# A change to a kernel

A Trainium2 kernel in raw Bass. Each change is traced through the code before it is run; then its result is given, and at the end why.

## The inputs

The reference program's inputs, by name, type and shape:

~~~text
x: float32 [6250, 256]
src: int32 [100000]
dst: int32 [100000]
edge_attr_64: float32 [100000, 64]
L0_gnn_W1: float32 [64, 256]
L0_gnn_b1: float32 [256]
L0_gnn_W2: float32 [256, 256]
L0_gnn_b2: float32 [256]
L0_gnn_U1: float32 [512, 256]
L0_gnn_c1: float32 [256]
L0_gnn_U2: float32 [256, 256]
L0_gnn_c2: float32 [256]
L0_ffn_gate_w: float32 [256, 8]
L0_ffn_gate_b: float32 [8]
L0_ffn_W1: float32 [8, 256, 512]
L0_ffn_b1: float32 [8, 512]
L0_ffn_W2: float32 [8, 512, 256]
L0_ffn_b2: float32 [8, 256]
~~~

## The kernel

This version passes the check below. Parts that the changes do not touch are left out, as marked.

~~~python
import concourse.bass as bass
import numpy as np
from concourse import mybir
from contextlib import ExitStack
F32 = mybir.dt.float32
F32R = mybir.dt.float32r
F16 = mybir.dt.float16
I32 = mybir.dt.int32
ALU = mybir.AluOpType
ACT = mybir.ActivationFunctionType
AX = mybir.AxisListType
P = 128
N_NODES = 6250
N_EDGES = 100000
D = 256
DC = D // P
NRBF = 64
NT = -(-N_NODES // P)
NPAD = NT * P
SUP = 512
ST = SUP // P
NS = -(-N_EDGES // SUP)
EPAD = NS * SUP
HALF_S = NS // 2
WIN = 64
PACK = 1 << 13
AW = NPAD + WIN
GT = 7
NG = NT // GT
GN = GT * P
GH = GN // 2
NE = 8
H = 512
HC = H // P
XB = 512
XT = XB // P
LIST = NPAD + XB
MOST = -(-NPAD // XB)
# ... lines 39 to 46 stand in the diff
class Alloc:
    def __init__(self, nc, ctx, stage):
        self.nc, self.ctx, self.stage = nc, ctx, stage
    def sb(self, name, shape, dt=F32):
        return self.ctx.enter_context(self.nc.sbuf_tensor(f"{self.stage}_{name}", shape, dt))
    def ps(self, name, shape):
        return self.ctx.enter_context(self.nc.psum_tensor(f"{self.stage}_{name}", shape, F32))
    def sem(self, name):
        return self.ctx.enter_context(self.nc.semaphore(f"{self.stage}_{name}"))
# ... lines 56 to 61 left out
def normalise(nc, node, aggr, x, scaled_h, dst_rows, seg_scratch, seg_table):
    with ExitStack() as ctx:
# ... lines 64 to 67 left out
        mv = [a.sb(f"mean_var{i}", [P, GT, nc.vector.BN_AGGR_DIM]) for i in range(3)]
# ... lines 69 to 71 left out
        shift = [a.sb(f"shift{i}", [P, GT]) for i in range(3)]
        rows = a.sb("dst_rows", [HALF_S, 2, SUP], I32)
# ... lines 74 to 78 left out
        zeros = a.sb("zeros", [1, NS])
        upto = a.sb("upto", [1, NS])
        table = a.sb("table", [1, NS, 4], I32)
        x_in = [a.sem(f"x_in{i}") for i in range(NG)]
        h_out = [a.sem(f"h_out{i}") for i in range(3)]
        h_ready = a.sem("h_ready")
        rows_in = a.sem("rows_in")
# ... lines 86 to 90 left out
        step = a.sem("vector_step")
# ... lines 92 to 95 left out
        x_v = x.rearrange("(g t p) d -> g p t d", p=P, t=GT)
        h_v = scaled_h.rearrange("(g t p) d -> g p t d", p=P, t=GT)
        block = ctx.enter_context(nc.Block())
        @block.gpsimd
        def _(pool):
            nc.gpsimd.iota(node[:], pattern=[[1, AW]], base=0, channel_multiplier=0,
                           allow_small_or_imprecise_dtypes=True).then_inc(start_made, 1)
            nc.gpsimd.memset(aggr[:], 0.0).then_inc(start_made, 1)
            pool.wait_ge(start_made, 2)
            pool.wait_ge(span_ready, 1)
            pool.dma_start(seg_scratch.rearrange("(a p) c -> p a c", a=2), span_i[:]).then_inc(span_out, 16)
            pool.wait_ge(span_out, 16)
            pool.dma_start(flat[:], seg_scratch.rearrange("(o s) c -> o s c", o=1)).then_inc(flat_in, 16)
            pool.wait_ge(table_ready, 1)
            pool.dma_start(seg_table, table[:]).then_inc(table_out, 16)
            pool.wait_ge(table_out, 16)
        @block.sync
        def _(sp):
            sp.dma_start(rows[:], dst_rows).then_inc(rows_in, 16)
            for g in range(NG):
                sp.dma_start(xin[g][:], x_v[g]).then_inc(x_in[g], 16)
        @block.scalar
        def _(act):
            def root(g):
                act.wait_ge(var_ready, g + 1)
                nc.scalar.activation(std[g % 3][:], var[g % 3][:], ACT.Sqrt).then_inc(std_ready, 1)
            root(0)
            root(1)
            for g in range(NG):
                act.wait_ge(scales_ready, g + 1)
                if g >= 3:
                    act.wait_ge(h_out[g % 3], 16 * (g // 3))
                for t in range(GT):
                    last = nc.scalar.activation(hout[g % 3][:, t, :], xin[g][:, t, :], ACT.Identity,
                                                bias=shift[g % 3][:, t:t + 1], scale=rstd[g % 3][:, t:t + 1])
                last.then_inc(h_ready, 1)
                if g + 2 < NG:
                    root(g + 2)
                act.wait_ge(h_ready, g + 1)
                act.dma_start(h_v[g], hout[g % 3][:]).then_inc(h_out[g % 3], 16)
            for i in range(3):
                act.wait_ge(h_out[i], 16 * ((NG + 2 - i) // 3))
        @block.vector
        def _(dve):
            n = [0]
            def link(ins):
                n[0] += 1
                ins.then_inc(step, 1)
                dve.wait_ge(step, n[0])
            def spans():
                dve.wait_ge(rows_in, 16)
# ... lines 147 to 153 left out
            def window_table():
# ... lines 155 to 164 left out
                nc.vector.tensor_copy(table[:, :, 2], upto[:]).then_inc(table_ready, 1)
# ... lines 166 to 199 left out
def edges(nc, node, aggr, rbf, src_cols, dst_cols, scaled_h, seg_table, w1, b1, w2, b2):
    with ExitStack() as ctx:
# ... lines 202 to 243 left out
        rows_in = [a.sem(f"rows_in{i}") for i in range(4)]
# ... lines 245 to 250 left out
        sum_done = a.sem("sum_done")
# ... lines 252 to 257 left out
        block = ctx.enter_context(nc.Block())
        NCONST = 9
        @block.sync
        def _(sp):
            sp.dma_start(src[:], src_cols).then_inc(src_in, 16)
            sp.dma_start(w1f[0:NRBF, :], w1).then_inc(consts_in, 16)
            sp.dma_start(w1f[NRBF:P, :], w1).then_inc(consts_in, 16)
            sp.dma_start(w2f[:], w2.rearrange("(c p) n -> p c n", p=P)).then_inc(consts_in, 16)
            sp.dma_start(b1c[:], b1).then_inc(consts_in, 16)
            sp.dma_start(b2f[0:1, :], b2).then_inc(consts_in, 16)
            sp.dma_start(b2f[32:33, :], b2).then_inc(consts_in, 16)
            sp.dma_start(dst[:], dst_cols).then_inc(consts_in, 16)
            sp.dma_start(table[:], seg_table).then_inc(consts_in, 16)
            sp.dma_start(starts[:], seg_table[0].partition_broadcast(P)).then_inc(consts_in, 16)
            def load(q, u, first):
                if not first:
                    sp.wait_ge(x_split, 2 * q - 2)
                cols = bass.ds(q * (2 * SUP), 2 * SUP)
                sp.dma_start(xr[u][0:NRBF, :], rbf[:, cols]).then_inc(x_in[u], 16)
                sp.dma_start(xr[u][NRBF:P, :], rbf[:, cols]).then_inc(x_in[u], 16)
            load(0, 0, True)
            load(1, 1, True)
            with sp.Fori(1, NS // 4) as i:
                for u in range(2):
                    load(i * 2 + u, u, False)
        @block.gpsimd
        def _(pool):
            nc.gpsimd.memset(b2parts[:].bitcast(F32), 0.0).then_inc(parts_zero, 1)
            pool.wait_ge(src_in, 16)
            def gather(k, u, first):
                if not first:
                    pool.wait_ge(msg_done, k - 3)
                nc.gpsimd.tensor_copy(idx[u][:], src[:, bass.ds(k * ST, ST)]).then_inc(idx_copied, 1)
                pool.wait_ge(idx_copied, k + 1)
                pool.sem_inc(idx_seen, 1)
                for t in range(ST):
                    nc.gpsimd.indirect_dma_start(
                        out=ghs[u][:, t, :], out_offset=None, in_=scaled_h,
                        in_offset=bass.IndirectOffsetOnAxis(ap=idx[u][:, t:t + 1], axis=0),
                    ).then_inc(rows_in[u], 16)
            for k in range(4):
                gather(k, k, True)
            with pool.Fori(1, NS // 4) as i:
                for u in range(4):
                    gather(i * 4 + u, u, False)
        @block.scalar
        def _(act):
# ... lines 305 to 327 left out
            def round_x(k, u, first, loaded):
# ... lines 329 to 331 left out
                part = xr[(u // 2) % 2][:, (u % 2) * SUP:(u % 2 + 1) * SUP]
                nc.scalar.activation(xs[u % 2][:], part, ACT.Copy).then_inc(xhi_done, 1)
            def step(k, u, start, loaded):
# ... lines 335 to 354 left out
        def _(dve):
            n = [0]
            def chain(ins):
                n[0] += 1
                ins.then_inc(prep, 1)
                dve.wait_ge(prep, n[0])
# ... lines 361 to 376 left out
            def split_x(k, u):
                dve.wait_ge(xhi_done, k + 1)
                part = xr[(u // 2) % 2][:, (u % 2) * SUP:(u % 2 + 1) * SUP]
                nc.vector.tensor_tensor(xs[u % 2][NRBF:P, :], part[NRBF:P, :], xs[u % 2][NRBF:P, :].bitcast(F32),
                                        ALU.subtract).then_inc(x_split, 1)
            def lo(k, u, first):
# ... lines 383 to 385 left out
                nc.vector.tensor_tensor(hlo[u % 2][:], hid[u % 2][:], hhi[u % 2][:].bitcast(F32),
                                        ALU.subtract).then_inc(lo_done, 1)
            def message(k, u, filled):
                dve.wait_ge(tanh_done, k + 1)
                dve.wait_ge(rows_in[u], filled)
                nc.vector.scalar_tensor_tensor(out=msg[u % 2][:], in0=msg[u % 2][:], scalar=1.0,
                                               in1=ghs[u][:].rearrange("p t d -> p (t d)"),
                                               op0=ALU.add, op1=ALU.mult).then_inc(msg_done, 1)
            def low_msg(k, u, first):
# ... lines 395 to 397 left out
                nc.vector.tensor_tensor(mlo[u][:], msg[u % 2][:], mhi[u][:], ALU.subtract).then_inc(mlo_done, 1)
# ... lines 399 to 402 left out
            def onehot(k, u, first):
                if not first:
                    dve.wait_ge(sum_done, k - 1)
                compare(oh[u % 2][:], k, 0).then_inc(onehot_done, 1)
            def add(k, u, first, word):
                w0 = nc.s_assert_within(word - word // PACK * PACK, 0, NPAD - 1,
                                        skip_runtime_bounds_check_because="it is a node")
                dve.wait_ge(sum_done, k + 1)
                if not first:
                    dve.wait_ge(sum_added, k)
                part = aggr[:, :, bass.ds(w0, WIN)]
                nc.vector.tensor_tensor(part, part, pg[u % 2][:, :, 0:WIN], ALU.add).then_inc(sum_added, 1)
                extra(k, u, word)
            def extra(k, u, word):
                with dve.If(word >= PACK):
                    w0 = entry(dve, table, k, 1)
                    before = entry(dve, table, k, 2)
                    with dve.Fori(0, word // PACK) as j:
# ... lines 421 to 428 left out
                        dve.wait_ge(extra_sum, before + j + 1)
                        part = aggr[:, :, bass.ds(start, WIN)]
                        nc.vector.tensor_tensor(part, part, pg[u % 2][:, :, 0:WIN], ALU.add)\
                            .then_inc(extra_added, 1)
                        dve.wait_ge(extra_added, before + j + 1)
            def step(k, u, start, filled, ahead=True):
# ... lines 435 to 467 left out
        def _(pe):
# ... lines 469 to 494 left out
            def segment(k, u, one_hot):
                for c in range(DC):
                    for t in range(ST):
                        part = slice(t * D + c * P, t * D + (c + 1) * P)
# ... lines 499 to 502 left out
            def window(k, u, first):
# ... lines 504 to 507 left out
                segment(k, u, oh[u % 2]).then_inc(sum_done, 1)
            def extra(k, u, word):
                with pe.If(word >= PACK):
                    before = entry(pe, table, k, 2)
                    with pe.Fori(0, word // PACK) as j:
                        pe.wait_ge(extra_onehot, before + j + 1)
                        segment(k, u, ohx).then_inc(extra_sum, 1)
                    pe.wait_ge(extra_added, before + word // PACK)
            def step(k, u, start):
# ... lines 517 to 527 left out
            with pe.Fori(2, NS // 4) as i:
                for u in range(4):
                    step(i * 4 + u, u, 8)
            layer2(NS - 1, (NS - 1) % 4, False)
            for k in range(NS - 3, NS):
# ... lines 533 to 544 stand in the diff
        c1c = a.sb("c1", [P, DC])
        c2r = a.sb("c2", [P, D])
        gb = a.sb("gate_b", [P, NE])
# ... lines 548 to 551 left out
        xg = [a.sb(f"x{i}", [P, GT, D]) for i in range(2)]
        hg = [a.sb(f"h{i}", [P, GT, D]) for i in range(2)]
# ... lines 554 to 560 stand in the diff
        var = a.sb("var", [P, GT])
        guess = a.sb("guess", [P, GT], I32)
# ... lines 563 to 565 left out
        prob = a.sb("prob", [P, GT, NE])
# ... lines 567 to 569 left out
        rank = a.sb("rank", [P, GT, NE])
        first = a.sb("first", [P, GT, NE])
        second = a.sb("second", [P, GT, NE])
# ... lines 573 to 578 stand in the diff
        pt = a.ps("pt", [P, 2, 512])
        pz = a.ps("pz", [P, 2, 512])
        pu = a.ps("pu", [P, 4, 512])
        plogit = pu[:, 3, 256:256 + GT * NE].rearrange("p (t e) -> p t e", e=NE)
        pplace = pu[:, 3, 320:320 + GT * NE]
        ptotal = pu[:, 3, 384:384 + NE]
# ... lines 585 to 591 stand in the diff
        turned = a.sem("turned")
        copied = a.sem("copied")
# ... lines 594 to 612 left out
        router_links = a.sem("router_links")
        route_links = a.sem("route_links")
        block = ctx.enter_context(nc.Block())
        NCONST = 6
        LOOPS = NG // 2
        def rows(ap, g):
            return ap[bass.ds(g * GN, GN), :].rearrange("(t p) d -> p t d", p=P)
        @block.sync
        def _(sp):
            sp.dma_start(u1f[:], u1.rearrange("(c p) n -> p c n", p=P)).then_inc(consts_in, 16)
            sp.dma_start(u2f[:], u2.rearrange("(c p) n -> p c n", p=P)).then_inc(consts_in, 16)
            sp.dma_start(gw[:], gate_w.rearrange("(c p) n -> p c n", p=P)).then_inc(consts_in, 16)
            sp.dma_start(c1c[:], c1).then_inc(consts_in, 16)
            sp.dma_start(c2r[:], c2.partition_broadcast(P)).then_inc(consts_in, 16)
            sp.dma_start(gb[:], gate_b.partition_broadcast(P)).then_inc(consts_in, 16)
            def load(g, u, early):
                if not early:
                    sp.wait_ge(base_links, g * 2 - 3)
# ... lines 631 to 646 stand in the diff
            with sp.Fori(1, LOOPS - 1) as i:
                for u in range(2):
                    load(i * 2 + u + 2, u, False)
                    store(i * 2 + u, u)
# ... lines 651 to 657 stand in the diff
        def _(pool):
            nc.gpsimd.memset(ident[:], 0.0).then_inc(mask_zero, 1)
# ... lines 660 to 666 stand in the diff
            nc.gpsimd.affine_select(out=below[:], in_=below[:], compare_op=ALU.is_gt, fill=0.0, base=0,
                                    pattern=[[1, P]], channel_multiplier=-1).then_inc(masks, 1)
            nc.gpsimd.affine_select(out=lower[:], in_=lower[:], compare_op=ALU.is_gt, fill=0.0, base=0,
                                    pattern=[[1, NE], [-1, NE]], channel_multiplier=0).then_inc(masks, 1)
            def scatter(g, u):
                pool.wait_ge(slots_done, g + 1)
                pool.sem_inc(slots_seen, 1)
                for t in range(GT):
                    for index in (ia[u], ib[u]):
                        nc.gpsimd.indirect_dma_start(
                            out=lists, out_offset=bass.IndirectOffsetOnAxis(ap=index[:, t:t + 1], axis=0),
                            in_=f[u][:, t, :], in_offset=None).then_inc(f_sent[u], 16)
# ... lines 679 to 682 left out
            pool.wait_ge(f_sent[0], 16 * 2 * GT * ((NG + 1) // 2))
            pool.wait_ge(f_sent[1], 16 * 2 * GT * (NG // 2))
# ... lines 685 to 691 left out
        def _(act):
# ... lines 693 to 704 left out
            def step(k, u):
# ... lines 706 to 717 left out
                if at_f:
                    act.wait_ge(shift_done, k)
                    nc.scalar.activation(prob[:], logit[:], ACT.Exp).then_inc(exp_done, 1)
# ... lines 721 to 730 left out
        def _(pe):
            mm = nc.tensor.matmul
            pe.wait_ge(consts_in, 16 * NCONST)
            pe.wait_ge(masks, 5)
# ... lines 735 to 780 left out
            def step(k, u, next_loaded):
# ... lines 782 to 825 left out
        def _(dve):
            dve.wait_ge(consts_in, 16 * NCONST)
            nc.vector.tensor_scalar(u1f[:, 0:DC, :], u1f[:, 0:DC, :], 1 / H_SCALE, None, ALU.mult)
# ... lines 829 to 834 stand in the diff
            def linker(sem, g, per_group):
                n = [0]
                def link(ins):
                    n[0] += 1
                    assert n[0] <= per_group
                    ins.then_inc(sem, 1)
                    dve.wait_ge(sem, g * per_group + n[0])
                return link
            def base(g, u, loaded):
# ... lines 844 to 857 left out
            def norm(g, u, before):
# ... lines 859 to 871 left out
                for _ in range(3):
                    link(nc.vector.tensor_tensor(half[:], rstd[:], rstd[:], ALU.mult))
                    link(nc.vector.tensor_tensor(half[:], half[:], var[:], ALU.mult))
                    link(nc.vector.tensor_scalar(half[:], half[:], -0.5, 1.5, ALU.mult, ALU.add))
                    link(nc.vector.tensor_tensor(rstd[:], rstd[:], half[:], ALU.mult))
# ... lines 877 to 883 stand in the diff
                link = linker(shift_links, g, 2)
                dve.wait_ge(logit_done, g + 1)
                link(nc.vector.tensor_tensor(logit[:], plogit, gb[:].unsqueeze(1).broadcast_to([P, GT, NE]),
                                             ALU.add))
# ... lines 888 to 895 stand in the diff
                link(nc.vector.reciprocal(top[:], top[:]))
                link(nc.vector.tensor_tensor(prob[:], prob[:], top[:].unsqueeze(2).broadcast_to([P, GT, NE]),
                                             ALU.mult))
                other = prob[:].unsqueeze(2).broadcast_to(wide)
# ... lines 900 to 902 left out
                link(nc.vector.tensor_tensor(ties[:], ties[:], lower[:].unsqueeze(1).broadcast_to(wide), ALU.mult))
                link(nc.vector.tensor_tensor(beats[:], beats[:], ties[:], ALU.add))
                link(nc.vector.tensor_reduce(rank[:], beats[:], AX.X, ALU.add))
# ... lines 906 to 916 stand in the diff
                link(nc.vector.tensor_tensor(place[:], pplace.rearrange("p (t e) -> p t e", e=NE),
                                             fill[:].unsqueeze(1).broadcast_to([P, GT, NE]), ALU.add))
                nc.vector.tensor_tensor(fill[:], fill[:], ptotal, ALU.add)
                nc.vector.tensor_tensor(first[:], first[:], place[:], ALU.mult)
# ... lines 921 to 929 stand in the diff
            def step(k, u, before, next_loaded):
                fixed = isinstance(k, int)
                if not fixed or k >= 1:
                    shift(k - 1)
# ... lines 934 to 940 stand in the diff
                    route(k - 1, 1 - u)
                if not fixed or k < NG - 1:
                    base(k + 1, 1 - u, next_loaded)
            base(0, 0, 32)
            step(0, 0, 0, 32)
            step(1, 1, 0, 64)
            with dve.Fori(1, LOOPS) as i:
                for u in range(2):
# ... lines 949 to 956 stand in the diff
        count_i = a.sb("count_i", [P, NE], I32)
        blocks_i = a.sb("blocks_i", [P, NE], I32)
        blocks_f = a.sb("blocks_f", [P, NE])
# ... lines 960 to 969 stand in the diff
        w1hi = [a.sb(f"w1hi{i}", [P, DC, H], F32R) for i in range(2)]
        w1lo = [a.sb(f"w1lo{i}", [P, DC, H], F32R) for i in range(2)]
        w2hi = [a.sb(f"w2hi{i}", [P, HC, D], F32R) for i in range(2)]
# ... lines 973 to 979 stand in the diff
        yt = a.sb("yt", [P, DC, XB])
        y = a.sb("y", [P, XT, D])
        px = a.ps("px", [P, 2, 512])
        pt = px[:].rearrange("p b n -> p (b n)").rearrange("p (c n) -> p c n", c=DC)
        py = px[:].rearrange("p b n -> p (b n)").rearrange("p (t d) -> p t d", d=D)
        p1 = a.ps("p1", [P, HC, XB])
        p2 = a.ps("p2", [P, DC, XB])
        consts_in = a.sem("consts_in")
# ... lines 988 to 994 stand in the diff
        w_split = a.sem("w_split")
        rows_in = a.sem("rows_in")
        turned = a.sem("turned")
        xhi_done = a.sem("xhi_done")
        xlo_done = a.sem("xlo_done")
# ... lines 1000 to 1002 left out
        glo_done = a.sem("glo_done")
# ... lines 1004 to 1006 left out
        y_done = a.sem("y_done")
        y_seen = a.sem("y_seen")
# ... lines 1009 to 1015 stand in the diff
            return eng.value_load(table[0:1, bass.ds(e, 1), column:column + 1].rearrange("o s c -> o (s c)"),
                                  min_val=0, max_val=most)
        def blocks_of(eng, e):
            word = entry(eng, e, 0, ALL * LISTED + MOST)
            before = nc.s_assert_within(word // LISTED, 0, ALL, skip_runtime_bounds_check_because=WHY)
            blocks = nc.s_assert_within(word & (LISTED - 1), 0, MOST,
                                        skip_runtime_bounds_check_because="NPAD rows fill MOST blocks")
            return blocks, before
        def each_block(eng, blocks, before, body):
            with eng.If(blocks > 0):
                with eng.Fori(0, blocks) as q:
                    m = nc.s_assert_within(before + q, 0, ALL - 1, skip_runtime_bounds_check_because=WHY)
                    body(m, q)
        def all_blocks(eng):
            blocks, before = blocks_of(eng, NE - 1)
# ... lines 1031 to 1035 left out
        def _(sp):
            def tail(e, u):
                row = entry(sp, e, 1, NPAD)
                out = lists[bass.ds(row + e * LIST, XB), :].rearrange("(t p) d -> p t d", p=P)
# ... lines 1040 to 1045 stand in the diff
            sp.wait_ge(table_done, 1)
            for e in range(2):
                tail(e, e)
            with sp.Fori(0, NE // 2) as i:
                for u in range(2):
                    e = i * 2 + u
                    blocks, before = blocks_of(sp, e)
# ... lines 1053 to 1057 left out
            for u in range(2):
                sp.wait_ge(tails_out[u], 16 * (NE // 2 + 1))
        @block.gpsimd
        def _(pool):
            nc.gpsimd.memset(zeros[:], 0.0).then_inc(zero_done, 1)
            nc.gpsimd.memset(ident[:], 0.0).then_inc(ident_done, 1)
            pool.wait_ge(ident_done, 1)
# ... lines 1065 to 1101 stand in the diff
            store(all_blocks(pool))
        @block.scalar
        def _(act):
# ... lines 1105 to 1111 left out
            act.dma_start(b1c[:], b1).then_inc(consts_in, 16)
            act.dma_start(b2c[:], b2).then_inc(consts_in, 16)
# ... lines 1114 to 1120 left out
            def body(m, e):
                for j in range(HC):
                    act.wait_ge(l1_done, m * HC + j + 1)
                    act.wait_ge(glo_done, m * HC + 1)
                    nc.scalar.activation(g[:, j, :], p1[:, j, :], ACT.Gelu, bias=column(b1c, e, j))\
                        .then_inc(gelu_done, 1)
                round_x(m + 1)
                act.wait_ge(l2_done, m + 2)
                for c in range(DC):
                    last = nc.scalar.activation(yt[:, c, :], p2[:, c, :], ACT.Identity, bias=column(b2c, e, c))
                last.then_inc(yt_done, 1)
# ... lines 1132 to 1141 left out
        def _(dve):
            n = [0]
            def chain(ins):
                n[0] += 1
                ins.then_inc(prep, 1)
                dve.wait_ge(prep, n[0])
# ... lines 1148 to 1154 left out
            chain(nc.vector.tensor_copy(blocks_i[:], blocks_f[:]))
            chain(nc.vector.tensor_scalar(blocks_i[:], blocks_i[:], XB.bit_length() - 1, None,
# ... lines 1157 to 1169 stand in the diff
                dve.wait_ge(w_in[u], loaded)
                nc.vector.tensor_copy(w1hi[u][:], w1f[u][:])
                nc.vector.tensor_copy(w2hi[u][:], w2f[u][:]).then_inc(split_step, 1)
                dve.wait_ge(split_step, step)
# ... lines 1174 to 1176 left out
            def x_low(m):
                dve.wait_ge(xhi_done, m + 1)
                nc.vector.tensor_tensor(xlo[:], pt, xhi[:].bitcast(F32), ALU.subtract).then_inc(xlo_done, 1)
# ... lines 1180 to 1187 stand in the diff
                    dve.wait_ge(ghi_done, m * HC + j + 1)
                    nc.vector.tensor_tensor(glo[:, j, :], g[:, j, :], ghi[:, j, :].bitcast(F32), ALU.subtract)\
# ... lines 1190 to 1196 stand in the diff
                    e = i * 2 + u
# ... lines 1198 to 1204 stand in the diff
            mm = nc.tensor.matmul
            pe.sem_inc(turned, 1)
# ... lines 1207 to 1209 left out
            def turn(m):
                pe.wait_ge(rows_in, m * 16 + 16)
                if not isinstance(m, int):
                    pe.wait_ge(y_done, m)
# ... lines 1214 to 1224 left out
            def body(m, u):
                pe.wait_ge(xlo_done, m + 2)
                for j in range(HC):
                    for c in range(DC):
                        hi, lo = (w[u][:, c, j * P:(j + 1) * P] for w in (w1hi, w1lo))
                        mm(p1[:, j, :], hi, xhi[:, c, :], start=c == 0, stop=False)
                        mm(p1[:, j, :], hi, xlo[:, c, :], start=False, stop=False)
                        last = mm(p1[:, j, :], lo, xhi[:, c, :], start=False, stop=c == DC - 1)
                    last.then_inc(l1_done, 1)
                turn(m + 1)
                pe.wait_ge(yt_done, m + 1)
                for j in range(HC):
                    if j == HC - 1:
                        pe.wait_ge(xlo_done, m + 3)
                        turn_back(m)
                    pe.wait_ge(glo_done, m * HC + j + 2)
                    for c in range(DC):
                        hi, lo = (w[u][:, j, c * P:(c + 1) * P] for w in (w2hi, w2lo))
                        mm(p2[:, c, :], hi, ghi[:, j, :], start=j == 0, stop=False)
                        mm(p2[:, c, :], hi, glo[:, j, :], start=False, stop=False)
                        last = mm(p2[:, c, :], lo, ghi[:, j, :], start=False, stop=j == HC - 1)
                last.then_inc(l2_done, 1)
            turn(0)
            with pe.Fori(0, NE // 2) as i:
                for u in range(2):
                    e = i * 2 + u
                    blocks, before = blocks_of(pe, e)
                    pe.wait_ge(w_split, e + 1)
                    each_block(pe, blocks, before, lambda m, q: body(m, u))
            total = all_blocks(pe)
            pe.wait_ge(yt_done, total + 1)
# ... lines 1256 to 1336 stand in the diff
    v = {name: np.asarray(a) for name, a in inputs.items()}
    def padded(a, rows, value=0):
# ... lines 1339 to 1371 left out
~~~

## The check

Each version is built for the chip and then run in the instruction-level simulator with its race detector on. The run must end, and the outputs must be finite and agree with the reference within bounds. A version can fail by a data race, a semaphore race, a deadlock, NaN or inf, wrong values, a read of memory that it has not written, or a refusal by the build. The simulator fills memory that was never written with NaN and refuses most reads of bytes that still belong to an earlier tile. The race detector takes semaphore waits and drains, with what follows from them, as order. Queue order serves between TensorE's matmuls and transposes, except in the row-tile case below; on another engine it does not order a compute instruction's write after an earlier compute instruction's read, whatever the distance. It also counts as data races, when nothing orders them, two engines on one PSUM bank and 32-partition quadrant, reads included; two matmuls from different row tiles of one tiling mode into one bank and quadrant; and two Pool instructions in which different Q7 cores both read or both write the same 16 partitions, the cores being counted from each operand's start partition. A wait on an engine's compute instruction covers its earlier compute instructions. Most reads of SBUF or PSUM bytes last written under another tensor's name are refused, padding included.

## Change 1, to the kernel above

~~~diff
--- before.py
+++ after.py
@@ -39,8 +39,8 @@
 ALL = 2 * NPAD // XB + NE
 LISTED = 1 << MOST.bit_length()
 WHY = "ALL blocks hold two rows per node however they are routed"
-CLEAR = -(-(ALL + 1) * XB // (NG * P))
-RES = CLEAR * NG * P
+DR = D + 4
+SPARE = NPAD + 1
 EPS = 1e-5
 H_SCALE = 512.0
 MSG_SCALE = 2 * H_SCALE
@@ -533,12 +533,10 @@
                 window(k, k % 4, False)
                 extra(k - 1, (k - 1) % 4, entry(pe, table, k - 1, 0))
             extra(NS - 1, (NS - 1) % 4, entry(pe, table, NS - 1, 0))
-def nodes(nc, aggr, route, x, scaled_h, x1_rows, lists, results, u1, c1, u2, c2, gate_w, gate_b):
-    slot_a, slot_b, weight_a, weight_b, fill, _, _ = route
+def nodes(nc, aggr, fill, x, scaled_h, x1_rows, lists, u1, c1, u2, c2, gate_w, gate_b):
     with ExitStack() as ctx:
         a = Alloc(nc, ctx, "node")
         BF = mybir.dt.bfloat16
-        zeros = a.sb("zeros", [P, 1, D])
         u1f = a.sb("u1", [P, 2 * DC, D])
         u2f = a.sb("u2", [P, DC, D])
         gw = a.sb("gate_w", [P, DC, NE])
@@ -554,7 +552,9 @@
         ht = [a.sb(f"ht{i}", [P, DC, GN]) for i in range(2)]
         s2 = a.sb("s2", [P, DC, GN])
         x1 = [a.sb(f"x1_{i}", [P, GT, D]) for i in range(2)]
-        f = [a.sb(f"f{i}", [P, GT, D]) for i in range(2)]
+        f = [a.sb(f"f{i}", [P, GT, DR]) for i in range(2)]
+        number = a.sb("number", [P, NE])
+        node_1 = a.sb("node_1", [P, NT])
         ft = a.sb("ft", [P, DC, GN])
         stats = a.sb("stats", [P, GT, nc.vector.BN_STATS_DIM])
         mv = a.sb("mean_var", [P, GT, nc.vector.BN_AGGR_DIM])
@@ -573,6 +573,7 @@
         chosen = a.sb("chosen", [P, GT, NE], BF)
         place = a.sb("place", [P, GT, NE])
         pick = a.sb("pick", [P, GT, NE])
+        named = a.sb("named", [P, GT, NE])
         slot_f = a.sb("slot_f", [P, 2, GT])
         ia = [a.sb(f"ia{i}", [P, GT], I32) for i in range(2)]
         ib = [a.sb(f"ib{i}", [P, GT], I32) for i in range(2)]
@@ -585,7 +586,6 @@
         cut = (slice(0, 4 * P), slice(4 * P, GN))
         consts_in = a.sem("consts_in")
         masks = a.sem("masks")
-        cleared = a.sem("cleared")
         mask_zero = a.sem("mask_zero")
         prep = a.sem("prep")
         x_in = [a.sem(f"x_in{i}") for i in range(2)]
@@ -631,16 +631,11 @@
                     sp.wait_ge(turned, 2 if isinstance(g, int) and g == 2 else g * 4 - 8)
                 sp.dma_start(xg[u][:], rows(x, g)).then_inc(x_in[u], 16)
                 sp.dma_start(hg[u][:], rows(scaled_h, g)).then_inc(x_in[u], 16)
-            def clear(g):
-                out = results[bass.ds(g * (CLEAR * P), CLEAR * P), :].rearrange("(t p) d -> p t d", p=P)
-                sp.dma_start(out, zeros[:].broadcast_to([P, CLEAR, D])).then_inc(cleared, 16)
             def store(g, u):
-                clear(g)
                 sp.wait_ge(x1_done, g + 1)
                 sp.dma_start(rows(x1_rows, g), x1[u][:]).then_inc(x1_out[u], 16)
             load(0, 0, True)
             load(1, 1, True)
-            sp.wait_ge(masks, 5)
             for g in range(2):
                 load(g + 2, g, False)
                 store(g, g)
@@ -651,7 +646,6 @@
             load(NG - 1, 0, False)
             for g in range(NG - 3, NG):
                 store(g, g % 2)
-            sp.wait_ge(cleared, 16 * NG)
             sp.wait_ge(x1_out[0], 16 * ((NG + 1) // 2))
             sp.wait_ge(x1_out[1], 16 * (NG // 2))
         @block.gpsimd
@@ -660,7 +654,8 @@
             nc.gpsimd.memset(below[:], 1.0).then_inc(mask_zero, 1)
             nc.gpsimd.memset(lower[:], 1.0).then_inc(mask_zero, 1)
             nc.gpsimd.memset(ones[:], 1.0).then_inc(masks, 1)
-            nc.gpsimd.memset(zeros[:], 0.0).then_inc(masks, 1)
+            nc.gpsimd.iota(node_1[:], pattern=[[P, NT]], base=1, channel_multiplier=1,
+                           allow_small_or_imprecise_dtypes=True).then_inc(masks, 1)
             pool.wait_ge(mask_zero, 3)
             nc.gpsimd.affine_select(out=ident[:], in_=ident[:], compare_op=ALU.not_equal, fill=1.0, base=0,
                                     pattern=[[-1, P]], channel_multiplier=1).then_inc(masks, 1)
@@ -829,6 +824,7 @@
             nc.vector.tensor_scalar(u1f[:, DC:, :], u1f[:, DC:, :], 1 / MSG_SCALE, None, ALU.mult).then_inc(prep, 1)
             for e in range(NE):
                 last = nc.vector.memset(fill[:, e:e + 1], float(e * LIST))
+                last = nc.vector.memset(number[:, e:e + 1], float(e))
             last.then_inc(prep, 1)
             dve.wait_ge(prep, 2)
             dve.wait_ge(masks, 5)
@@ -877,7 +873,7 @@
                 if not isinstance(g, int) or g >= 2:
                     dve.wait_ge(f_sent[u], before * (32 * GT))
                 for t in range(GT):
-                    last = nc.vector.tensor_scalar(f[u][:, t, :], x1[u][:, t, :], mv[:, t, 0:1],
+                    last = nc.vector.tensor_scalar(f[u][:, t, 0:D], x1[u][:, t, :], mv[:, t, 0:1],
                                                    rstd[:, t:t + 1], ALU.subtract, ALU.mult)
                 last.then_inc(f_done, 1)
             def shift(g):
@@ -888,8 +884,8 @@
                 link(nc.vector.tensor_reduce(top[:], logit[:], AX.X, ALU.max))
                 nc.vector.tensor_tensor(logit[:], logit[:], top[:].unsqueeze(2).broadcast_to([P, GT, NE]),
                                         ALU.subtract).then_inc(shift_done, 1)
-            def router(g):
-                link = linker(router_links, g, 10)
+            def router(g, u):
+                link = linker(router_links, g, 9)
                 wide = [P, GT, NE, NE]
                 dve.wait_ge(exp_done, g + 1)
                 link(nc.vector.tensor_reduce(top[:], prob[:], AX.X, ALU.add))
@@ -906,11 +902,14 @@
                 nc.vector.tensor_scalar(chosen[:], rank[:], 2.0, None, ALU.is_lt).then_inc(chosen_done, 1)
                 nc.vector.tensor_scalar(first[:], rank[:], 0.0, None, ALU.is_equal)
                 link(nc.vector.tensor_scalar(second[:], rank[:], 1.0, None, ALU.is_equal))
-                tiles = bass.ds(g * GT, GT)
-                link(nc.vector.tensor_tensor(pick[:], first[:], prob[:], ALU.mult))
-                nc.vector.tensor_reduce(weight_a[:, tiles], pick[:], AX.X, ALU.add)
+                nc.vector.tensor_tensor(named[:], first[:], number[:].unsqueeze(1).broadcast_to([P, GT, NE]),
+                                        ALU.mult)
+                nc.vector.tensor_tensor(pick[:], first[:], prob[:], ALU.mult)
                 link(nc.vector.tensor_tensor(rank[:], second[:], prob[:], ALU.mult))
-                nc.vector.tensor_reduce(weight_b[:, tiles], rank[:], AX.X, ALU.add)
+                nc.vector.tensor_reduce(f[u][:, :, D], named[:], AX.X, ALU.add)
+                nc.vector.tensor_reduce(f[u][:, :, D + 1], pick[:], AX.X, ALU.add)
+                nc.vector.tensor_reduce(f[u][:, :, D + 2], rank[:], AX.X, ALU.add)
+                nc.vector.tensor_copy(f[u][:, :, D + 3], node_1[:, bass.ds(g * GT, GT)])
             def route(g, u):
                 link = linker(route_links, g, 3)
                 dve.wait_ge(place_done, g + 1)
@@ -921,9 +920,6 @@
                 link(nc.vector.tensor_tensor(second[:], second[:], place[:], ALU.mult))
                 nc.vector.tensor_reduce(slot_f[:, 0, :], first[:], AX.X, ALU.add)
                 link(nc.vector.tensor_reduce(slot_f[:, 1, :], second[:], AX.X, ALU.add))
-                tiles = bass.ds(g * GT, GT)
-                nc.vector.tensor_copy(slot_a[:, tiles], slot_f[:, 0, :])
-                nc.vector.tensor_copy(slot_b[:, tiles], slot_f[:, 1, :])
                 nc.vector.tensor_copy(ia[u][:], slot_f[:, 0, :])
                 nc.vector.tensor_copy(ib[u][:], slot_f[:, 1, :]).then_inc(slots_done, 1)
                 dve.wait_ge(slots_done, g + 1)
@@ -934,7 +930,7 @@
                 if not fixed or k < NG:
                     update(k, u)
                 if not fixed or k >= 1:
-                    router(k - 1)
+                    router(k - 1, 1 - u)
                 if not fixed or k < NG:
                     norm(k, u, before)
                 if not fixed or k >= 1:
@@ -949,8 +945,7 @@
                     step(i * 2 + u, u, i, i * 32 + (32 if u == 0 else 64))
             for k in range(NG - 1, NG + 1):
                 step(k, k % 2, k // 2, None)
-def experts(nc, route, lists, results, w1, b1, w2, b2):
-    slot_a, slot_b, _, _, fill, index_a, index_b = route
+def experts(nc, fill, lists, results, w1, b1, w2, b2):
     with ExitStack() as ctx:
         a = Alloc(nc, ctx, "exp")
         count = a.sb("count", [P, NE])
@@ -960,10 +955,9 @@
         packed = a.sb("packed", [P, NE])
         upto = a.sb("upto", [P, NE])
         nought = a.sb("nought", [P, NE])
-        shift = a.sb("shift", [P, NE])
-        moved = [[a.sb(f"moved{c}{i}", [P, NT]) for i in range(2)] for c in "ab"]
+        number = a.sb("number", [P, NE])
         table = a.sb("table", [P, NE, 2], I32)
-        zeros = a.sb("zeros", [P, XT, D])
+        zeros = a.sb("zeros", [P, XT, DR])
         ident = a.sb("ident", [P, P])
         w1f = [a.sb(f"w1f{i}", [P, DC, H]) for i in range(2)]
         w2f = [a.sb(f"w2f{i}", [P, HC, D]) for i in range(2)]
@@ -973,7 +967,14 @@
         w2lo = [a.sb(f"w2lo{i}", [P, HC, D], F32R) for i in range(2)]
         b1c = a.sb("b1c", [P, NE, HC])
         b2c = a.sb("b2c", [P, NE, DC])
-        rows = a.sb("rows", [P, XT, D])
+        rows = a.sb("rows", [P, XT, DR])
+        behind_f = a.sb("behind_f", [P, XT, DR - D])
+        is_first = a.sb("is_first", [P, XT])
+        other = a.sb("other", [P, XT])
+        part = a.sb("part", [P, XT])
+        weight = a.sb("weight", [P, XT])
+        target = a.sb("target", [P, XT])
+        index = a.sb("index", [P, XT], I32)
         xhi, xlo = a.sb("xhi", [P, DC, XB], F32R), a.sb("xlo", [P, DC, XB], F32R)
         g = a.sb("g", [P, HC, XB])
         ghi, glo = a.sb("ghi", [P, HC, XB], F32R), a.sb("glo", [P, HC, XB], F32R)
@@ -988,7 +989,6 @@
         zero_done = a.sem("zero_done")
         ident_done = a.sem("ident_done")
         table_done = a.sem("table_done")
-        upto_done = a.sem("upto_done")
         tails_out = [a.sem(f"tails_out{i}") for i in range(2)]
         tails_seen = a.sem("tails_seen")
         w_in = [a.sem(f"w_in{i}") for i in range(2)]
@@ -1009,7 +1009,8 @@
         y_out = a.sem("y_out")
         y_free = a.sem("y_free")
         prep = a.sem("prep")
-        index_links = a.sem("index_links")
+        taken = a.sem("taken")
+        rank_links = a.sem("rank_links")
         split_step = a.sem("split_step")
         block = ctx.enter_context(nc.Block())
         def entry(eng, e, column, most):
@@ -1040,6 +1041,7 @@
                 sp.dma_start(out, zeros[:]).then_inc(tails_out[u], 16)
             def load(m, row):
                 sp.wait_ge(turned, m + 1)
+                sp.wait_ge(taken, m + 1)
                 sp.dma_start(rows[:], lists[bass.ds(row, XB), :].rearrange("(t p) d -> p t d", p=P))\
                     .then_inc(rows_in, 16)
             sp.wait_ge(zero_done, 1)
@@ -1065,37 +1067,15 @@
             nc.gpsimd.affine_select(out=ident[:], in_=ident[:], compare_op=ALU.not_equal, fill=1.0, base=0,
                                     pattern=[[-1, P]], channel_multiplier=1).then_inc(ident_done, 1)
             pool.sem_inc(y_free, 1)
-            n = [0]
-            def link(ins):
-                n[0] += 1
-                ins.then_inc(index_links, 1)
-                pool.wait_ge(index_links, n[0])
-            pool.wait_ge(upto_done, 1)
-            link(nc.gpsimd.tensor_scalar(shift[:], upto[:], 1.0, float(XB), ALU.add, ALU.mult))
-            for e in range(NE - 1, 0, -1):
-                link(nc.gpsimd.tensor_tensor(shift[:, e:e + 1], shift[:, e:e + 1], shift[:, e - 1:e], ALU.subtract))
-            link(nc.gpsimd.tensor_scalar(shift[:, 1:NE], shift[:, 1:NE], float(LIST), None, ALU.subtract))
-            pairs = ((slot_a, moved[0]), (slot_b, moved[1]))
-            for slot, (total, part) in pairs:
-                last = nc.gpsimd.tensor_scalar(total[:], slot[:], shift[:, 0:1], None, ALU.add)
-            link(last)
-            for e in range(1, NE):
-                for slot, (total, part) in pairs:
-                    last = nc.gpsimd.tensor_scalar(part[:], slot[:], float(e * LIST), shift[:, e:e + 1],
-                                                   ALU.is_ge, ALU.mult)
-                link(last)
-                for slot, (total, part) in pairs:
-                    last = nc.gpsimd.tensor_tensor(total[:], total[:], part[:], ALU.add)
-                link(last)
-            nc.gpsimd.tensor_copy(index_a[:], moved[0][0][:])
-            nc.gpsimd.tensor_copy(index_b[:], moved[1][0][:])
             pool.wait_ge(table_done, 1)
             def store(m):
                 pool.wait_ge(y_done, m + 2)
                 pool.sem_inc(y_seen, 1)
-                pool.dma_start(results[bass.ds(m * XB, XB), :].rearrange("(t p) d -> p t d", p=P), y[:])\
-                    .then_inc(y_out, 16)
-                pool.wait_ge(y_out, m * 16 + 16)
+                for t in range(XT):
+                    nc.gpsimd.indirect_dma_start(
+                        out=results, out_offset=bass.IndirectOffsetOnAxis(ap=index[:, t:t + 1], axis=0),
+                        in_=y[:, t, :], in_offset=None).then_inc(y_out, 16)
+                pool.wait_ge(y_out, m * (16 * XT) + 16 * XT)
                 pool.sem_inc(y_free, 1)
             with pool.Fori(0, NE) as e:
                 each_block(pool, *blocks_of(pool, e), lambda m, q: store(m))
@@ -1157,13 +1137,16 @@
                                           ALU.logical_shift_right))
             chain(nc.vector.tensor_copy(blocks_f[:], blocks_i[:]))
             chain(nc.vector.tensor_tensor_scan(upto[:], blocks_f[:], nought[:], 0.0, ALU.add, ALU.add))
-            nc.vector.tensor_tensor(upto[:], upto[:], blocks_f[:], ALU.subtract).then_inc(upto_done, 1)
-            dve.wait_ge(upto_done, 1)
+            chain(nc.vector.tensor_tensor(upto[:], upto[:], blocks_f[:], ALU.subtract))
             chain(nc.vector.tensor_scalar(packed[:], upto[:], float(LISTED), None, ALU.mult))
             chain(nc.vector.tensor_tensor(packed[:], packed[:], blocks_f[:], ALU.add))
             nc.vector.tensor_copy(table[:, :, 0], packed[:]).then_inc(table_done, 1)
             nc.vector.memset(yt[:], 0.0).then_inc(yt_done, 1)
-            for start in (xlo_done, glo_done, y_done):
+            for e in range(NE):
+                nc.vector.memset(number[:, e:e + 1], float(e))
+            nc.vector.memset(weight[:], 0.0)
+            chain(nc.vector.memset(target[:], 0.0))
+            for start in (xlo_done, glo_done, y_done, taken):
                 dve.sem_inc(start, 1)
             dve.wait_ge(table_done, 1)
             def split(u, loaded, step):
@@ -1180,8 +1163,28 @@
             def leave(m):
                 dve.wait_ge(returned, m + 1)
                 dve.wait_ge(y_free, m + 1)
-                nc.vector.tensor_copy(y[:], py).then_inc(y_done, 1)
-            def body(m):
+                nc.vector.tensor_copy(index[:], target[:])
+                nc.vector.tensor_tensor(y[:], py, weight[:].unsqueeze(2).broadcast_to([P, XT, D]), ALU.mult)\
+                    .then_inc(y_done, 1)
+            def take(m):
+                dve.wait_ge(rows_in, m * 16 + 16)
+                nc.vector.tensor_copy(behind_f[:], rows[:, :, D:]).then_inc(taken, 1)
+                dve.wait_ge(taken, m + 2)
+            def ranks(m, e):
+                n = [0]
+                def link(ins):
+                    n[0] += 1
+                    ins.then_inc(rank_links, 1)
+                    dve.wait_ge(rank_links, m * 4 + n[0])
+                link(nc.vector.tensor_scalar(is_first[:], behind_f[:, :, 0],
+                                             number[:, bass.ds(e, 1)], None, ALU.is_equal))
+                link(nc.vector.tensor_scalar(other[:], is_first[:], -1.0, 1.0, ALU.mult, ALU.add))
+                nc.vector.tensor_tensor(part[:], is_first[:], behind_f[:, :, 1], ALU.mult)
+                nc.vector.scalar_tensor_tensor(out=target[:], in0=other[:], scalar=float(SPARE),
+                                               in1=behind_f[:, :, 3], op0=ALU.mult, op1=ALU.add)
+                link(nc.vector.tensor_tensor(weight[:], other[:], behind_f[:, :, 2], ALU.mult))
+                link(nc.vector.tensor_tensor(weight[:], weight[:], part[:], ALU.add))
+            def body(m, e):
                 for j in range(HC):
                     dve.wait_ge(gelu_done, m * HC + j + 1)
                     nc.vector.tensor_copy(ghi[:, j, :], g[:, j, :]).then_inc(ghi_done, 1)
@@ -1190,7 +1193,10 @@
                         .then_inc(glo_done, 1)
                 x_low(m + 1)
                 leave(m)
+                ranks(m, e)
+                take(m + 1)
             split(0, 32, 1)
+            take(0)
             x_low(0)
             with dve.Fori(0, NE // 2) as i:
                 for u in range(2):
@@ -1198,7 +1204,7 @@
                     blocks, before = blocks_of(dve, e)
                     dve.wait_ge(l2_done, before + 1)
                     split(1 - u, i * 32 + (32 if u == 0 else 64), e + 2)
-                    each_block(dve, blocks, before, lambda m, q: body(m))
+                    each_block(dve, blocks, before, lambda m, q: body(m, e))
             leave(all_blocks(dve))
         @block.tensor
         def _(pe):
@@ -1256,81 +1262,61 @@
             pe.wait_ge(xlo_done, total + 2)
             pe.wait_ge(y_done, total + 1)
             turn_back(total)
-def combine(nc, route, x1_rows, results, out):
-    _, _, weight_a, weight_b, _, index_a, index_b = route
+def combine(nc, x1_rows, results, out):
     with ExitStack() as ctx:
         a = Alloc(nc, ctx, "comb")
-        x1 = [a.sb(f"x1_{i}", [P, GT, D]) for i in range(2)]
-        ya = [a.sb(f"ya{i}", [P, GT, D]) for i in range(2)]
-        yb = [a.sb(f"yb{i}", [P, GT, D]) for i in range(2)]
-        x1_in = [a.sem(f"x1_in{i}") for i in range(2)]
-        y_in = [a.sem(f"y_in{i}") for i in range(2)]
+        x1 = [a.sb(f"x1_{i}", [P, GT, D]) for i in range(3)]
+        ya = [a.sb(f"ya{i}", [P, GT, D]) for i in range(3)]
+        yb = [a.sb(f"yb{i}", [P, GT, D]) for i in range(3)]
+        rows_in = [a.sem(f"rows_in{i}") for i in range(3)]
         half_done = a.sem("half_done")
         sum_done = a.sem("sum_done")
-        sent = [a.sem(f"sent{i}") for i in range(2)]
+        sent = [a.sem(f"sent{i}") for i in range(3)]
         block = ctx.enter_context(nc.Block())
-        x_v = x1_rows.rearrange("(g t p) d -> g p t d", p=P, t=GT)
-        o_v = out.rearrange("(g t p) d -> g p t d", p=P, t=GT)
+        def group(rows, g):
+            return rows[g * GN:(g + 1) * GN, :].rearrange("(t p) d -> p t d", p=P)
         @block.sync
         def _(sp):
             for g in range(NG):
-                if g >= 2:
-                    sp.wait_ge(sent[g % 2], 16 * (g // 2))
-                sp.dma_start(x1[g % 2][:], x_v[g]).then_inc(x1_in[g % 2], 16)
-        @block.gpsimd
-        def _(pool):
-            for g in range(NG):
-                if g >= 2:
-                    pool.wait_ge(sum_done, g - 1)
-                for t in range(GT):
-                    for slot, y in ((index_a, ya), (index_b, yb)):
-                        nc.gpsimd.indirect_dma_start(
-                            out=y[g % 2][:, t, :], out_offset=None, in_=results,
-                            in_offset=bass.IndirectOffsetOnAxis(ap=slot[:, g * GT + t:g * GT + t + 1], axis=0),
-                        ).then_inc(y_in[g % 2], 16)
+                if g >= 3:
+                    sp.wait_ge(sent[g % 3], 16 * (g // 3))
+                sp.dma_start(x1[g % 3][:], group(x1_rows, g)).then_inc(rows_in[g % 3], 16)
+                sp.dma_start(ya[g % 3][:], group(results[1:], g)).then_inc(rows_in[g % 3], 16)
+                sp.dma_start(yb[g % 3][:], group(results[SPARE + 1:], g)).then_inc(rows_in[g % 3], 16)
         @block.vector
         def _(dve):
             for g in range(NG):
-                dve.wait_ge(x1_in[g % 2], 16 * (g // 2 + 1))
-                dve.wait_ge(y_in[g % 2], 16 * 2 * GT * (g // 2 + 1))
-                for step, (weight, y) in enumerate(((weight_a, ya), (weight_b, yb))):
-                    for t in range(GT):
-                        tile = g * GT + t
-                        last = nc.vector.scalar_tensor_tensor(
-                            out=x1[g % 2][:, t, :], in0=y[g % 2][:, t, :], scalar=weight[:, tile:tile + 1],
-                            in1=x1[g % 2][:, t, :], op0=ALU.mult, op1=ALU.add)
-                    if step == 0:
-                        last.then_inc(half_done, 1)
-                        dve.wait_ge(half_done, g + 1)
-                last.then_inc(sum_done, 1)
+                dve.wait_ge(rows_in[g % 3], 48 * (g // 3 + 1))
+                x, first, second = x1[g % 3], ya[g % 3], yb[g % 3]
+                nc.vector.tensor_tensor(x[:], x[:], first[:], ALU.add).then_inc(half_done, 1)
+                dve.wait_ge(half_done, g + 1)
+                nc.vector.tensor_tensor(x[:], x[:], second[:], ALU.add).then_inc(sum_done, 1)
         @block.scalar
         def _(act):
             for g in range(NG):
                 act.wait_ge(sum_done, g + 1)
-                act.dma_start(o_v[g], x1[g % 2][:]).then_inc(sent[g % 2], 16)
-            act.wait_ge(sent[0], 16 * ((NG + 1) // 2))
-            act.wait_ge(sent[1], 16 * (NG // 2))
+                act.dma_start(group(out, g), x1[g % 3][:]).then_inc(sent[g % 3], 16)
+            for i in range(3):
+                act.wait_ge(sent[i], 16 * ((NG + 2 - i) // 3))
 def build(nc, x, src_cols, dst_cols, dst_rows, rbf, w1, b1, w2, b2, u1, c1, u2, c2,
           gate_w, gate_b, ew1, eb1, ew2, eb2, out):
     scaled_h = nc.dram_tensor("scaled_h", (NPAD, D), F32, kind="Internal").ap()
     seg_scratch = nc.dram_tensor("seg_scratch", (NS, 2), I32, kind="Internal").ap()
     seg_table = nc.dram_tensor("seg_table", (1, NS, 4), I32, kind="Internal").ap()
     x1_rows = nc.dram_tensor("x1_rows", (NPAD, D), F32, kind="Internal").ap()
-    lists = nc.dram_tensor("lists", (NE * LIST, D), F32, kind="Internal").ap()
-    results = nc.dram_tensor("results", (RES, D), F32, kind="Internal").ap()
+    lists = nc.dram_tensor("lists", (NE * LIST, DR), F32, kind="Internal").ap()
+    results = nc.dram_tensor("results", (2 * SPARE, D), F32, kind="Internal").ap()
     with ExitStack() as ctx:
         a = Alloc(nc, ctx, "all")
-        route = (a.sb("slot_a", [P, NT]), a.sb("slot_b", [P, NT]),
-                 a.sb("weight_a", [P, NT]), a.sb("weight_b", [P, NT]), a.sb("fill", [P, NE]),
-                 a.sb("index_a", [P, NT], I32), a.sb("index_b", [P, NT], I32))
+        fill = a.sb("fill", [P, NE])
         with ExitStack() as inner:
             aggr = inner.enter_context(nc.sbuf_tensor("aggr", [P, DC, AW], F32))
             with nc.sbuf_tensor("node", [P, AW], F32) as node:
                 normalise(nc, node, aggr, x, scaled_h, dst_rows, seg_scratch, seg_table)
                 edges(nc, node, aggr, rbf, src_cols, dst_cols, scaled_h, seg_table, w1, b1, w2, b2)
-            nodes(nc, aggr, route, x, scaled_h, x1_rows, lists, results, u1, c1, u2, c2, gate_w, gate_b)
-        experts(nc, route, lists, results, ew1, eb1, ew2, eb2)
-        combine(nc, route, x1_rows, results, out)
+            nodes(nc, aggr, fill, x, scaled_h, x1_rows, lists, u1, c1, u2, c2, gate_w, gate_b)
+        experts(nc, fill, lists, results, ew1, eb1, ew2, eb2)
+        combine(nc, x1_rows, results, out)
 def kernel(**inputs):
     import concourse.bacc as bacc
     from concourse.bass_utils import run_bass_kernel_spmd
~~~

### Trace

1. Hunks in order.
- Constants: `CLEAR`, `RES` go; `DR = 260`, `SPARE = 6273`.
- `nodes`: `zeros`, `cleared`, `clear(g)` and SP's `masks` wait go; `f` widens to `DR`; new `number`, `node_1`, `named`.
- Pool: the `zeros` memset becomes an iota into `node_1`, also incrementing `masks`.
- DVE: memsets of `number`; `norm` writes `f[u][:, t, 0:D]`; `router(g, u)` has 9 links and writes `f[u][:, :, D..D+3]`; `route` loses the `slot_a/b` copies.
- `experts`: `rows`, `zeros` widen; new `behind_f`, `is_first`, `other`, `part`, `weight`, `target`, `index`, semaphores `taken`, `rank_links`; `upto_done`, `index_links` go.
- SP `load` waits `taken`; Pool loses the index block, `store` becomes 4 scatters; DVE gains `take`, `ranks`, a weighted `leave`.
- `combine`: three slots, plain DMAs; `build`: `lists` width 260, `results` 12546 rows.

2. Counts in `nodes`. `masks`: ones, iota, three `affine_select` = 5, matching `wait_ge(masks, 5)`. Router links: reduce, reciprocal, prob mult, lines 900 to 902 (left out; old total 10 gives two links there: 3+2+3+1+2 = 11 disagrees, so one link there: 3+1+3+1+2 = 10). New: 3+1+3+`second`+`rank` = 9. Agrees with `linker(router_links, g, 9)`.

3. Router ordering on DVE. `named` and `pick` are unlinked, but the link on `rank` follows them and covers earlier instructions, so the three reduces read finished data. `named` reads `first`, covered by the `second` link. Rewrites of `named` and `pick` in the next group follow the links of `route(g)`, which cover the reduces. `route` rewrites `pick`? It writes `place`, `first`, `second` only, and their router readers lie before the `rank` link. `number` is covered by `prep` 2, since `last` is now the final `number` memset, issued after all `fill` memsets.

4. `f[u][:, :, D:]` against the scatter. `step(k, u)` calls `router(k-1, 1-u)`, the slot of group k-1. The earlier reader is the scatter of group k-3; `norm(k-1)` in the previous step waited `f_sent[u] >= before * 224` (14 DMAs × 16 per group), covering it. The scatter of group k-1 waits `slots_done`, incremented by the last copy of `route`, after the router's writes. All 260 columns are written. Does PE read `f` whole? Lines 735 to 780 are left out; column slices below `D` are disjoint from the new writes.

5. `taken` counts. The start `sem_inc` gives 1, `take(0)` gives 2, `take(m)` gives m+2 and waits for that. The calls of `load` (lines 1053 to 1057) are left out. PE shows the numbering: `turned` starts at 1, `turn(0)` precedes the loop, `turn(m+1)` runs in every body and waits `rows_in >= (m+1)*16+16`, so total+1 loads exist. `load(m)` waits `turned >= m+1`, meaning `turn(m-1)` done; `taken >= m+1` means `take(m-1)` done, the same shape. `take(total)` waits the same load as `turn(total)`.

6. A cycle? `load(m+2)` needs `take(m+1)`, at the end of DVE body m. PE body m+1 needs it at `turn(m+2)`, after `xlo_done >= m+3`. DVE body m needs `returned >= m+1` from `turn_back(m)` in PE body m, which needs `xlo_done >= m+3` from `x_low(m+1)`, earlier in DVE body m. `leave(m)` needs `y_free >= m+1`: `store(m-1)`, needing `y_done >= m+1` from `leave(m-1)`. All point backwards; no cycle.

7. Semaphore race on `taken`? The initial `sem_inc` follows `chain(...)`; the `take(0)` increment comes later on the same engine. SP's wait for 1 could be met by either increment only if they were unordered; `take(0)` waits `rows_in >= 16`, which follows `load(0)`, which follows SP's wait for 1. Closed. Later: the increment to m+2 needs load m, issued after SP's wait for m+1.

8. Block alignment. `turn_back(m)` runs before `l2_done` of block m, so `leave(m)` emits block m-1. `leave(0)` uses the memsets: `weight` 0, `target` 0, `yt` 0, so zeros go to row 0. In body m, `behind_f` holds block m (from `take(m)`); `ranks(m, e)` then prepares `leave(m+1)`, which emits block m. `leave(total)` uses `ranks(total-1)`. Aligned. `e` belongs to block m.

9. Same-engine hazards in `leave`, `ranks`, `take`. `leave` reads `target` and `weight`; `ranks` writes them after two links, and the first link's wait covers `leave`. `is_first` is written after `take`'s wait, covering old readers. `part` and `target` are covered by link 3, `weight` by link 4. `take(m+1)` writes `behind_f` after link 4's wait. `rank_links` reaches 4m+4 per body. `index` and `y` are written after `y_free >= m+1`, which follows `y_out >= 64m`; Pool reads `index` after `y_done >= m+2`, which covers the copy. Pool's `y_out` wait of 64m+64 is the full count of four DMAs.

10. Targets. First choice: row node+1, 1..6272. Second: 6273+node+1, 6274..12545 < 12546. `combine` reads `results[1:]` rows 1..6272 and `results[6274:]` up to 12545; all padded nodes are routed, so each row is scattered once. Tail rows are zeros: for e = 0, `is_first` = 1, target 0; otherwise target 6273. Neither row is read.

11. Dummy rows. `leave(0)` sends four scatters, all indices 0, in flight together with no wait between them; tail blocks do likewise to row 0 or 6273. The Trainium skill, "DMA: Bandwidth & Descriptors", states that nothing orders DMAs across engines and that repeated indices leave one writer's data. These are unordered write-write accesses to the same DRAM bytes. Independently, the passing scatter into `lists` has 14 unordered DMAs with disjoint rows, so the detector either resolves actual rows or does not track the indirect side as a whole tensor. If it resolves rows, `store(0)` overlaps on row 0 on every run: t = 0..3 each write those 1024 bytes, and only the wait after the loop follows. The printed lines contain nothing that orders them.

12. Other places. The lookahead load after the last block and rows beyond the tail: loads stay within count+512 rows, written by scatter or `tail` at full `DR` width; the row for the extra load is in omitted lines. `combine`: `rows_in` 48 per trip; at g = 3 `sent[0] >= 16` covers store and, through `sum_done`, the reads of `ya`, `yb`; final waits 48, 32, 32 match groups {0,3,6}, {1,4}, {2,5}. Space: 9 × 7168 = 64512 bytes. The scalar `number[:, bass.ds(e, 1)]` is an SBUF pointer at a register offset; `py` is the only PSUM input in `leave`. The removed Pool block took only `upto_done` and `index_links` waits.

13. Weighing. Counts, alignment and coverage close. The one open fault is step 11: four unordered scatters onto row 0 of `results` in `store(0)`, certain on every schedule and a race by the check's definition, though the values are unaffected. Whether the detector resolves indirect destinations is not printed. The forecast is a data race at the first `store`, with a pass the next most likely outcome.

Verdict before the run: it fails with a data race (chance of passing: 45 in 100).

### Result

The version failed with a data race.

~~~text
RaceCondition: Single-core race (core 0)
WRITE(results) without proper synchronization with prior op WRITE(results) that updates exp_y_out to 16, but this WRITE only waited on exp_y_out >= 0. Both are SDMA packets (numbered per (queue, engine) ring, over the whole run, in the order their producers registered them): prior is packets on SWDGE queue 0 (qPoolDynamic) engines 0,1,2,3,4,5,6,7,8,9,10,11,12,13,14,15 (#885 on engine 0); current is packets on SWDGE queue 0 (qPoolDynamic) engines 0,1,2,3,4,5,6,7,8,9,10,11,12,13,14,15 (#886 on engine 0): the two DMAs spray these bytes over their engines differently (or the simulator does not kno [cut]
Prior Instruction I-5944 :  PL DMACopy out=[dt.float32@results_set:[[256, 12546], [1, 256]]] in=[dt.float32@exp_y_set:[[1024, 128], [1, 256]], dt.int32@exp_index_set:[[4, 128], [1, 1]], R[Pool_last_index_5942]] queue=qPoolDynamic mode=Copy oob_is_err=True cce_op=AluOpType.bypass single_packet=False ant_dge_precooked=False  update:S[exp_y_out]+=16
Current Instruction I-5947 :  PL DMACopy out=[dt.float32@results_set:[[256, 12546], [1, 256]]] in=[dt.float32@exp_y_set+256:[[1024, 128], [1, 256]], dt.int32@exp_index_set+1:[[4, 128], [1, 1]], R[Pool_last_index_5945]] queue=qPoolDynamic mode=Copy oob_is_err=True cce_op=AluOpType.bypass single_packet=False ant_dge_precooked=False  update:S[exp_y_out]+=16
~~~

## Trying a fix

Step 11 found it. I-5944 and I-5947 are the scatters for t = 0 and t = 1 in `store(0)` (`exp_index_set`, then `exp_index_set+1`). The prior one brings `exp_y_out` to 16; the current one waited for 0. Every scatter needs the preceding one's full count.

~~~diff
--- before.py
+++ after.py
@@ -1076,5 +1076,5 @@
                         out=results, out_offset=bass.IndirectOffsetOnAxis(ap=index[:, t:t + 1], axis=0),
                         in_=y[:, t, :], in_offset=None).then_inc(y_out, 16)
-                pool.wait_ge(y_out, m * (16 * XT) + 16 * XT)
+                    pool.wait_ge(y_out, m * (16 * XT) + 16 * (t + 1))
                 pool.sem_inc(y_free, 1)
             with pool.Fori(0, NE) as e:
~~~

Each scatter now lands before the next is issued, within a block and across blocks. The last wait in the loop is still 64m + 64, so `y_free` keeps its meaning and no cycle or space is added. Row 0 is still repeated inside one DMA; the message pairs two DMAs and does not complain of the first alone, and nothing reads that row. The remaining risk is a fault later in `experts` or in `combine`, which the run had not reached. Chance of passing: 82 in 100.

The patched version passed the check.

The run confirms that a wait after each scatter cures the fault for the check, and that the indices repeated inside one DMA here, on rows of zeros in `store(0)`, pass it; the version was not run on a chip. "Every scatter needs the preceding one's full count" is too wide: scatters to distinct rows need no order. The patch adds more order than needed and gives up the overlap of a block's four scatters. No other printed place needs mending.

## Why change 1 failed

The rule is on the Trainium skill page "DMA: Bandwidth & Descriptors": two DMAs that write the same bytes are ordered by a wait on the first one's completion semaphore, not by a shared queue. Before the change one plain DMA stored each block into rows of its own, and its wait came before the next store.

On a chip a row repeated within one DMA keeps one writer's data, by the same page. Rows 0 and 6273 are never read by `combine`, so the outputs would stand (not run).

On a chip. Only the checker objects to this; by the code and the pages no harm to the result on a chip follows (not run).

The trace in hindsight. Step 11 decided it, with the range of `target` from step 10. Two details are inexact: step 3 says `route` writes `place`, `first` and `second` only, while it also writes `fill`, `slot_f`, `ia` and `ib`, none of which is `pick`; and step 11 says `leave(0)` sends the scatters, which Pool sends in `store(0)`. The doubt in steps 11 and 13, whether the detector resolves indirect destinations, is settled by the failing run: it got past the 14 unordered scatters of `nodes` into disjoint rows of `lists`, and stopped at the first pair that shares a row. The second case named in step 11, tail rows on row 0 or 6273, lies later than the point where that run stopped; in the patched version the same waits order it. Steps 2, 4, 5 and 12 rested on left-out lines; step 2 inferred one link there from the old total of 10.

To carry over. When a plain store becomes several indirect scatters with no wait between them, work out the index values for the priming trip and for padding rows. A shared dummy row makes the DMAs overlap, so give the filler rows of different scatters different destinations or put a wait between those scatters.
